# A change to a kernel

A Trainium2 kernel in Tile. Each change is traced through the code before it is run; then its result is given, and at the end why.

## The kernel

This version passes the check below. Parts that the changes do not touch are left out, as marked.

~~~python
from contextlib import ExitStack
import concourse.bass as bass
import concourse.tile as tile
from concourse import mybir
from concourse._compat import with_exitstack
from concourse.masks import make_identity
F32 = mybir.dt.float32
BF16 = mybir.dt.bfloat16
I32 = mybir.dt.int32
AF = mybir.ActivationFunctionType
OP = mybir.AluOpType
AX = mybir.AxisListType
PE = mybir.EngineType.PE
P = 128
N = 3125
D = 128
E = 53125
NB = (N + P - 1) // P
NP = NB * P
TAIL = N - (NB - 1) * P
BANK = 512
BPB = BANK // P
NCH = (NB + BPB - 1) // BPB
EP = 125
EC = E // EP
NT = (E + NB * (P - 1)) // P
NT = (NT + 7) // 8 * 8
REC = 4
GRP = 8
RB = 2 * BANK
EPS = 1e-5
W = 16
TE = (E + P - 1) // P
# ... lines 34 to 40 stand in the diff
PADDST = 4095
@with_exitstack
def any_order(ctx: ExitStack, tc: tile.TileContext, a: dict, out: bass.AP):
    nc = tc.nc
    R8 = a["L1_gnn_W"].shape[0]
    R16, NBASE = a["L2_gnn_comp"].shape
    NL = a["L0_gnn_W1"].shape[0]
    DE = a["edge_attr_32"].shape[1]
    const = ctx.enter_context(tc.tile_pool(name="const", bufs=1))
    dram = ctx.enter_context(tc.tile_pool(name="dram", bufs=1, space=bass.MemoryType.DRAM))
    psum = ctx.enter_context(tc.tile_pool(name="psum", bufs=1, space=bass.MemoryType.PSUM))
    PS = psum.tile([P, NCH, BANK], F32, name="PS")
    acc = PS.rearrange("p k c -> p (k c)")
    aux = psum.tile([P, BANK], F32, name="aux")
    slots = dram.tile([P * NT, REC], F32, name="slots")
    xtab = [dram.tile([NP, D], F32, name=f"xtab{l}") for l in range(NL)]
# ... lines 57 to 59 left out
    ident = const.tile([P, P], F32, name="ident")
    make_identity(nc, ident)
    iota_row = const.tile([P, P], F32, name="iota_row")
    nc.gpsimd.iota(iota_row, pattern=[[1, P]], base=0, channel_multiplier=0,
                   allow_small_or_imprecise_dtypes=True)
    iota_p = const.tile([P, 1], F32, name="iota_p")
    nc.gpsimd.iota(iota_p, pattern=[[0, 1]], base=0, channel_multiplier=1,
                   allow_small_or_imprecise_dtypes=True)
    zeros = const.tile([P, BANK], F32, name="zeros")
    nc.vector.memset(zeros, 0.0)
    ones = const.tile([P, P], F32, name="ones")
    nc.vector.memset(ones, 1.0)
    eps = const.tile([P, 1], F32, name="eps")
    nc.vector.memset(eps, EPS)
    x_sb = const.tile([P, NB, D], F32, name="x_sb")
    xT = const.tile([P, NP], F32, name="xT")
    dl = const.tile([P, NT], F32, name="dl")
    srcI = const.tile([P, NT], I32, name="srcI")
# ... lines 78 to 84 left out
    def load(name, shape, src):
        t = const.tile(shape, src.dtype, name=name)
        nc.scalar.dma_start(t, src)
        return t
    def row(ap, n):
        return bass.AP(tensor=ap.tensor, offset=ap.offset, ap=[[0, P], [1, n]])
    with tc.tile_pool(name="bins", bufs=1) as bp:
        raw = {}
        for n_, eng in (("dst", nc.sync), ("src", nc.scalar), ("edge_type_8", nc.sync), ("edge_type_16", nc.scalar)):
            raw[n_] = bp.tile([EP, EC], I32, name=f"raw_{n_}")
# ... lines 95 to 105 left out
        nc.vector.tensor_scalar(blkI, raw["dst"], 7, None, op0=OP.arith_shift_right)
        blk = bp.tile([EP, EC], F32, name="blk")
        nc.vector.tensor_copy(blk, blkI)
        dstf = bp.tile([EP, EC], F32, name="dstf")
        nc.vector.tensor_copy(dstf, raw["dst"])
        nc.vector.tensor_copy(meta[:, :, 0], raw["src"])
        nc.vector.scalar_tensor_tensor(meta[:, :, 1], blk, -float(P), dstf, op0=OP.mult, op1=OP.add)
        nc.vector.tensor_copy(meta[:, :, 2], raw["edge_type_8"])
        nc.vector.tensor_copy(meta[:, :, 3], raw["edge_type_16"])
# ... lines 115 to 122 left out
        before = bp.tile([P, P], F32, name="before")
        nc.vector.tensor_scalar(before, iota_row, iota_p, None, op0=OP.is_gt)
# ... lines 125 to 134 left out
        base = bp.tile([P, NB], F32, name="base")
# ... lines 136 to 148 left out
        nc.vector.scalar_tensor_tensor(rowI, posI, float(NT), tileI, op0=OP.mult, op1=OP.add)
# ... lines 150 to 156 left out
        nc.gpsimd.iota(iota_t, pattern=[[1, NT]], base=0, channel_multiplier=0,
                       allow_small_or_imprecise_dtypes=True)
# ... lines 159 to 164 left out
        W1 = load("W1", [P, NL, D], a["L0_gnn_W1"].rearrange("l i o -> i l o"))
        W2 = load("W2", [P, NL, D], a["L0_gnn_W2"].rearrange("l i o -> i l o"))
        with nc.allow_non_contiguous_dma(reason="a few columns"):
            b1 = load("b1", [P, NL], a["L0_gnn_b1"].rearrange("l o -> o l"))
            compT = load("compT", [NBASE, R16], a["L2_gnn_comp"].rearrange("r b -> b r"))
        b2 = load("b2", [P, NL * D], row(a["L0_gnn_b2"], NL * D))
        rW = load("rW", [P, R8, D], a["L1_gnn_W"].rearrange("r i o -> i r o"))
        root = load("root", [P, D], a["L1_gnn_root"])
# ... lines 173 to 184 left out
        gloop = load("gloop", [P, D], a["L3_gnn_loop_weight"])
# ... lines 186 to 198 left out
    gat = ctx.enter_context(tc.tile_pool(name="gat", bufs=8))
    ohp = ctx.enter_context(tc.tile_pool(name="ohp", bufs=6))
    big = ctx.enter_context(tc.tile_pool(name="big", bufs=1))
    wk = ctx.enter_context(tc.tile_pool(name="wk", bufs=2))
    bases = ctx.enter_context(tc.tile_pool(name="bases", bufs=1))
    def blocks(j):
        b0 = j * BPB
        return b0, min(BPB, NB - b0)
# ... lines 207 to 211 left out
        _, v = nc.values_load_multi_w_load_instructions(
            boff[0:1, which, t0:t0 + GRP], engines=[PE], min_val=0, max_val=most,
            skip_runtime_bounds_check_because="a count of at most NB - 1 blocks, times a constant")
        return v
    def gather(dst, table, idx):
        nc.gpsimd.indirect_dma_start(out=dst, out_offset=None, in_=table,
                                     in_offset=bass.IndirectOffsetOnAxis(ap=idx, axis=0))
    def aggregate(table, idx, weight=None, feature_major=False, beside=None):
# ... lines 220 to 223 left out
                xg = gat.tile([P, D], F32, name="xg")
# ... lines 225 to 238 left out
        off = offsets(t0, 1, (NB - 1) * R8)
# ... lines 240 to 243 left out
        off = offsets(t0, 1, (NB - 1) * R8)
# ... lines 245 to 254 left out
        ws = wk.tile([P, GRP, R8], F32, name="ws")
# ... lines 256 to 258 left out
    def layer_norm(r, dst, nb):
        s = wk.tile([P, BPB], F32, name="ln_s")
        nc.vector.tensor_reduce(s[:, :nb], r, AX.X, OP.add)
        nc.vector.tensor_scalar(s[:, :nb], s[:, :nb], 1.0 / D, None, op0=OP.mult)
        nc.vector.tensor_tensor(r, r, s[:, :nb].unsqueeze(2).to_broadcast([P, nb, D]), OP.subtract)
        sq = wk.tile([P, BPB, D], F32, name="ln_sq")
        nc.scalar.activation(sq[:, :nb, :], r, AF.Square)
        v = wk.tile([P, BPB], F32, name="ln_v")
        nc.vector.tensor_reduce(v[:, :nb], sq[:, :nb, :], AX.X, OP.add)
        nc.scalar.activation(v[:, :nb], v[:, :nb], AF.Sqrt, bias=eps, scale=1.0 / D)
        nc.vector.reciprocal(v[:, :nb], v[:, :nb])
        nc.vector.tensor_tensor(dst, r, v[:, :nb].unsqueeze(2).to_broadcast([P, nb, D]), OP.mult)
    def transpose_x(j):
        b0, nb = blocks(j)
        for k in range(nb):
            nc.tensor.transpose(PS[:, j, k * P:(k + 1) * P], x_sb[:, b0 + k, :], ident)
        nc.scalar.copy(xT[:, b0 * P:(b0 + nb) * P], PS[:, j, :nb * P])
    def residual(j):
        b0, nb = blocks(j)
# ... lines 278 to 283 left out
        rows = table.rearrange("(n r) o -> n (r o)", r=w.shape[1])
# ... lines 285 to 291 left out
                to = wk.tile([P, RB], F32, name="to", bufs=2)
# ... lines 293 to 298 left out
    wrel = const.tile([P, R16, D], F32, name="wrel")
    def relation_weights():
        oc = D // 8
        for o0 in range(0, D, oc):
            ws = bases.tile([NBASE, D, oc], F32, name="wsrc")
            nc.sync.dma_start(ws, a["L2_gnn_weight"][:, :, o0:o0 + oc])
            for o in range(oc):
                nc.tensor.matmul(aux[:, o * R16:(o + 1) * R16], ws[:, :, o], compT, start=True, stop=True)
            nc.vector.tensor_copy(wrel[:, :, o0:o0 + oc], aux[:, :oc * R16].rearrange("p (o r) -> p r o", r=R16))
    nc.tensor.matmul(aux[:, :NB * R8], zeros[:, :P], zeros[:, :NB * R8], start=True, stop=False,
                     skip_group_check=True)
    hT = big.tile([P, NP], F32, name="hT")
    yT = big.tile([P, NP], F32, name="yT")
    cur = x_sb
    for l in range(NL):
# ... lines 314 to 316 left out
        aggregate(a["x"] if l == 0 else xtab[l - 1][:, :], srcI, feature_major=True,
                  beside=(count, means, None)[min(l, 2)])
# ... lines 319 to 325 left out
        new = big.tile([P, NB, D], F32, name="xl", bufs=2)
# ... lines 327 to 343 left out
        cur = new
# ... lines 345 to 351 left out
        b0, nb = blocks(j)
# ... lines 353 to 360 left out
    for n_, idx in (("xs", esrc), ("xd", edst)):
# ... lines 362 to 375 left out
    nc.scalar.activation(alpha, alpha, AF.Sigmoid, bias=ab2[:R16, :])
    nc.tensor.matmul(aux[:, :R16], alpha.to_broadcast([R16, P]), ident[:R16, :R16], start=True, stop=True)
    nc.vector.tensor_tensor(wrel, wrel, aux[:, :R16].unsqueeze(2).to_broadcast([P, R16, D]), OP.mult)
    u_sb = big.tile([P, NP], F32, name="hT")
    for j in range(NCH):
        b0, nb = blocks(j)
# ... lines 382 to 390 left out
        b0, nb = blocks(j)
# ... lines 392 to 399 left out
    def gated(to, ps):
        nc.vector.tensor_tensor(to, ps, gbias, OP.add)
        pr = wk.tile([P, RB], F32, name="pr", bufs=1)
# ... lines 403 to 409 left out
    relation_table(gW, g8, gated)
    for b in range(NB):
        nc.tensor.matmul(acc[:, b * P:(b + 1) * P], xT[:, b * P:(b + 1) * P], gloop, start=b % BPB == 0, stop=False,
                         skip_group_check=True)
    aggregate(g8[:, :], t8I)
    for j in range(NCH):
        b0, nb = blocks(j)
        r = residual(j)
        y = wk.tile([P, BPB, D], F32, name="y", bufs=2)
        layer_norm(r[:, :nb], y[:, :nb], nb)
        full = min(nb, NB - 1 - b0)
        if full:
            nc.sync.dma_start(out[b0 * P:(b0 + full) * P, :].rearrange("(b p) d -> p b d", p=P), y[:, :full])
# ... lines 423 to 428 stand in the diff
    R16, NBASE = a["L2_gnn_comp"].shape
# ... lines 430 to 461 stand in the diff
    ab1 = load("ab1", [1, D], a["L2_gnn_attn_b1"].rearrange("(a o) -> a o", a=1))
    aw2 = load("aw2", [P, D], row(a["L2_gnn_attn_w2"], D))
    ab2 = load("ab2", [P, 1], row(a["L2_gnn_attn_b2"], 1))
    upd = load("upd", [P, D], a["L2_gnn_update"])
    gW = load("gW", [P, R8, D], a["L3_gnn_W"].rearrange("r i o -> i r o"))
# ... lines 467 to 514 stand in the diff
            skip_runtime_bounds_check_because="offsets are held between zero and the most by the arithmetic that makes them")
        return v
    def gather(dst, table, idx):
        nc.gpsimd.indirect_dma_start(out=dst, out_offset=None, in_=table,
                                     in_offset=bass.IndirectOffsetOnAxis(ap=idx, axis=0))
    def one_hot(n, key, name, bufs=6):
        oh = ohp.tile([P, n], F32, name=name, bufs=bufs)
        nc.vector.tensor_scalar(oh, iota[:, :n], key, None, op0=OP.is_equal)
        return oh
    def last_tile(b):
# ... lines 525 to 608 stand in the diff
        b = 0
        for t in range(TE):
            while nextk < NSB and t == first_tile(nextk * SBB):
                s = big.tile([P, (SBN + 2 * W) * R16], F32, name="sums", bufs=2)
# ... lines 613 to 618 stand in the diff
                of = {k: values(shift[0:1, k, t:t + len(group)], (SBN + W) * nr)
                      for k in range(NSB) if any(first_tile(k * SBB) <= u <= last_tile(min(NB, (k + 1) * SBB) - 1) for u in group)}
                if gated or count:
                    oc = values(offs[0:1, t:t + len(group)], N - 1)
            xg = gat.tile([P, GX], F32, name="xg")
            gather(xg[:, :width], table, srcI[:, t:t + 1])
            if gated:
                rg = wk.tile([P, R8], F32, name="rg", bufs=4)
                nc.vector.scalar_tensor_tensor(rg, iota[:, :R8], et8[:, t:t + 1], xg[:, D:GX],
                                               op0=OP.is_equal, op1=OP.mult)
                g = wk.tile([P, 1], F32, name="g", bufs=4)
                nc.vector.tensor_reduce(g, rg, AX.X, OP.add)
                oh = ohp.tile([P, W * nr], F32, name=f"oh{nr}")
# ... lines 632 to 636 left out
            ps = psum.tile([P, TE], F32, name="pw", bufs=3)
# ... lines 638 to 641 left out
            if gated or count:
                pc = ps[:R8, 2 * P:2 * P + W]
                nc.tensor.matmul(pc, rg, one_hot(W, dlr[:, t:t + 1], "ohw"), start=True, stop=True)
                w = cnt[:, bass.ds(oc[t % GRP], W)]
                nc.vector.tensor_tensor(w, pc, w, OP.add)
            while b < NB and t == last_tile(b):
                k = b // SBB
                at = W + (b - k * SBB) * P
                finish(b, sums[k][:, at * nr:(at + P) * nr].rearrange("p (d r) -> p r d", r=nr))
                b += 1
    def by_relation(b, s, w, nr, first):
        pb = psum.tile([P, D], F32, name="pb", bufs=2)
        first(pb)
        for r in range(nr):
            nc.tensor.matmul(pb, s[:, r, :], w[:, r, :], start=False, stop=r == nr - 1)
        return pb
    def residual(b, pb):
# ... lines 659 to 665 stand in the diff
        ci = wk.tile([R8, P], F32, name="ci")
        nc.vector.tensor_scalar(ci, cnt[:, blk], 1.0, None, op0=OP.max)
        nc.vector.reciprocal(ci, ci)
        pr = psum.tile([P, 2 * BANK], F32, name="pr", bufs=1)
        for r in range(R8):
            nc.tensor.matmul(pr[:, r * P:(r + 1) * P], sel[:, r, :], ci, start=True, stop=True)
# ... lines 672 to 684 stand in the diff
    nc.vector.tensor_copy(eaT, pt[:2 * DE, :R16])
# ... lines 686 to 692 stand in the diff
        nc.vector.tensor_copy(gT, pt[:, :R16])
        ends.append(gT)
    pb = psum.tile([P, D], F32, name="pb", bufs=2)
    nc.tensor.matmul(pb[:R16, :D], ends[0], aw1s, start=True, stop=False)
    nc.tensor.matmul(pb[:R16, :D], ends[1], aw1d, start=False, stop=False)
    nc.tensor.matmul(pb[:R16, :D], eaT, aw1e, start=False, stop=False)
    nc.tensor.matmul(pb[:R16, :D], ones[0:1, :R16], ab1, start=False, stop=True)
    eh = const.tile([R16, D], F32, name="f_eh")
    nc.vector.scalar_tensor_tensor(eh, pb[:R16, :D], 0.0, aw2[:R16, :], op0=OP.max, op1=OP.mult)
    alpha = const.tile([R16, 1], F32, name="f_alpha")
    nc.vector.tensor_reduce(alpha, eh, AX.X, OP.add)
    nc.scalar.activation(alpha, alpha, AF.Sigmoid, bias=ab2[:R16, :])
    pt = psum.tile([P, P], F32, name="pt", bufs=1)
    nc.tensor.matmul(pt[:, :R16], alpha.to_broadcast([R16, P]), ident[:R16, :R16], start=True, stop=True)
    nc.vector.tensor_tensor(wrel, wrel, pt[:, :R16].unsqueeze(2).to_broadcast([P, R16, D]), OP.mult)
    V = const.tile([P, R8], F32, name="f_V")
    gconst = const.tile([P, R8], F32, name="f_gconst")
    for h in range(0, R8, BPB):
        gbias = wk.tile([P, BANK], F32, name="hT", bufs=2)
        nc.scalar.dma_start(gbias, row(a["L3_gnn_bias_term"][h:h + BPB], BANK))
        ggw = wk.tile([P, BANK], F32, name="yT", bufs=2)
        nc.scalar.dma_start(ggw, row(a["L3_gnn_gate_weight"][h:h + BPB], BANK))
        nc.vector.tensor_tensor(gbias, gbias, ggw, OP.mult)
        nc.vector.tensor_reduce(gconst[:, h:h + BPB], gbias.rearrange("p (r o) -> p r o", o=D), AX.X, OP.add)
        nc.vector.tensor_tensor(ggw, gW[:, h:h + BPB, :].rearrange("p r o -> p (r o)"), ggw, OP.mult)
        nc.vector.tensor_reduce(V[:, h:h + BPB], ggw.rearrange("p (r o) -> p r o", o=D), AX.X, OP.add)
# ... lines 719 to 748 stand in the diff
@with_exitstack
# ... lines 750 to 781 stand in the diff
            lasts = bass.AP(tensor=e.tensor, offset=e.offset + P - 1, ap=[[1, 1], [P, FULL]])
# ... lines 783 to 792 stand in the diff
        nc.vector.tensor_sub(span, hi, lo)
        nc.vector.tensor_scalar(bad[:, 1, :], span, float(W - 1), None, op0=OP.is_gt)
        nc.vector.tensor_scalar(bad[:, 2, :FULL], span[:, :FULL], 1.0, None, op0=OP.is_lt)
        drift = tmp.tile([1, TE], F32, name="drift")
        nc.gpsimd.iota(drift, pattern=[[1, TE]], base=0, channel_multiplier=0,
                       allow_small_or_imprecise_dtypes=True)
# ... lines 799 to 804 stand in the diff
        nc.vector.tensor_reduce(found, inner, AX.XY, OP.add)
        rows = tmp.tile([1, 1], F32, name="rows")
        nc.vector.tensor_reduce(rows, bad, AX.XY, OP.add)
# ... lines 808 to 817 stand in the diff
        any_order(tc, a, out)
_INS = ['x', 'src', 'dst', 'edge_attr_32', 'edge_attr_32_n2', 'edge_type_16', 'edge_type_8',
        'L0_gnn_W1', 'L0_gnn_b1', 'L0_gnn_W2', 'L0_gnn_b2', 'L1_gnn_W', 'L1_gnn_root', 'L1_gnn_bias',
        'L2_gnn_weight', 'L2_gnn_comp', 'L2_gnn_attn_w1', 'L2_gnn_attn_b1', 'L2_gnn_attn_w2', 'L2_gnn_attn_b2',
        'L2_gnn_update', 'L3_gnn_W', 'L3_gnn_bias_term', 'L3_gnn_gate_weight', 'L3_gnn_gate_bias',
        'L3_gnn_loop_weight']
def kernel(**inputs):
    import numpy as _np
    import concourse.bacc as _bacc
# ... lines 827 to 838 left out
~~~

## The check

Each version is built for the chip and then run in the instruction-level simulator with its race detector on. The run must end, and the outputs must be finite and agree with the reference within bounds. A version can fail by a data race, a semaphore race, a deadlock, NaN or inf, wrong values, a read of memory that it has not written, or a refusal by the build. The simulator fills memory that was never written with NaN and refuses most reads of bytes that still belong to an earlier tile. Tile gives a tile its slot at its first write; tiles of one tag take their slots in the order in which the code first writes them, while other ready work may be reordered; a deadlock over slots is found when the kernel is built. The race detector takes semaphore waits and drains, with what follows from them, as order. Queue order serves between TensorE's matmuls and transposes, except in the row-tile case below; on another engine it does not order a compute instruction's write after an earlier compute instruction's read, whatever the distance. It also counts as data races, when nothing orders them, two engines on one PSUM bank and 32-partition quadrant, reads included; two matmuls from different row tiles of one tiling mode into one bank and quadrant; and two Pool instructions in which different Q7 cores both read or both write the same 16 partitions, the cores being counted from each operand's start partition. A wait on an engine's compute instruction covers its earlier compute instructions. Most reads of SBUF or PSUM bytes last written under another tensor's name are refused, padding included.

## Change 1, to the kernel above

~~~diff
--- before.py
+++ after.py
@@ -34,7 +34,11 @@
 FULL = TE - 1
 LASTN = E - FULL * P
 QR = TE // 4
-SBB = 3
+F16 = mybir.dt.float16
+WK = W + 1
+NK = NB * WK
+GIN_A = 2048
+SBB = 4
 NSB = (NB + SBB - 1) // SBB
 SBN = SBB * P
 DRIFT = 44.0
@@ -423,6 +427,198 @@
         if full < nb:
             nc.sync.dma_start(out[(NB - 1) * P:, :], y[:TAIL, full])
 @with_exitstack
+def gin_layers(ctx: ExitStack, tc: tile.TileContext, a: dict, pre: dict, outer: ExitStack, eps, srcI, xtab):
+    nc = tc.nc
+    NL = a["L0_gnn_W1"].shape[0]
+    ident, keys, lo, hi = (pre[k] for k in ("ident", "keys", "lo", "hi"))
+    dram = ctx.enter_context(tc.tile_pool(name="g_dram", bufs=1, space=bass.MemoryType.DRAM))
+    psum = ctx.enter_context(tc.tile_pool(name="g_psum", bufs=1, space=bass.MemoryType.PSUM))
+    big = ctx.enter_context(tc.tile_pool(name="g_big", bufs=1, side="right"))
+    wk = ctx.enter_context(tc.tile_pool(name="g_wk", bufs=1, side="right"))
+    xsd = [dram.tile([NP, 3, D], BF16, name=f"xsd{l}") for l in range(NL - 1)]
+    sup = [(0, GIN_A), (GIN_A, N)]
+    AT = [big.tile([P, NB, c1 - c0 + 2 * W], BF16, name=f"AT{k}") for k, (c0, c1) in enumerate(sup)]
+    xs = [big.tile([P, BPB if j < NCH - 1 else NB - BPB * (NCH - 1), 3, D], BF16, name=f"xs{j}") for j in range(NCH)]
+    nc.vector.memset(xs[NCH - 1], 0.0)
+    b1 = wk.tile([P, NL], F32, name="b1")
+    with nc.allow_non_contiguous_dma(reason="a few columns"):
+        nc.scalar.dma_start(b1, a["L0_gnn_b1"].rearrange("l o -> o l"))
+    def cols(j):
+        c0 = j * BANK
+        c1 = min(N, c0 + BANK)
+        k = 0 if c0 < GIN_A else 1
+        return c0, c1 - c0, k, c0 - sup[k][0] + W
+    def last_tile(c1):
+        return min(TE - 1, int((c1 + DRIFT) * E / (N * P)))
+    def first_tile(c0):
+        return max(0, int((c0 - DRIFT - W) * E / (N * P)))
+    def values(rowap, engine, most):
+        _, v = nc.values_load_multi_w_load_instructions(
+            rowap, engines=[engine], min_val=0, max_val=most,
+            skip_runtime_bounds_check_because="offsets are held between zero and the most by the arithmetic that makes them")
+        return v
+    def split(xn, to, nb, rows=P):
+        for i in range(3):
+            if i < 2:
+                nc.scalar.copy(to[:rows, :nb, i, :], xn[:rows, :nb, :])
+                nc.vector.tensor_tensor(xn[:rows, :nb, :], xn[:rows, :nb, :], to[:rows, :nb, i, :], OP.subtract)
+            else:
+                nc.vector.tensor_copy(to[:rows, :nb, i, :], xn[:rows, :nb, :])
+    def blocks(j):
+        b0 = j * BPB
+        return b0, min(BPB, NB - b0)
+    def first_parts(j):
+        b0, nb = blocks(j)
+        xn = wk.tile([P, BPB, D], F32, name="xn")
+        rows = P if b0 + nb < NB else TAIL
+        nc.sync.dma_start(xn[:rows, :nb, :], a["x"][b0 * P:b0 * P + (nb - 1) * P + rows, :].rearrange(
+            "(b p) d -> p b d", p=rows))
+        split(xn, xs[j], nb, rows)
+    def add_self(k):
+        c0, c1 = sup[k]
+        for b in range(c0 // P, (c1 + P - 1) // P):
+            m = min(P, N - b * P)
+            o = AT[k][:, b, b * P - c0 + W:b * P - c0 + W + m]
+            nc.vector.tensor_tensor(o, o, identh[:, :m], OP.add)
+    W1, W2, b2 = {}, {}, {}
+    def weights(l):
+        W1[l] = wk.tile([P, D], F32, name="W1", bufs=2)
+        nc.scalar.dma_start(W1[l], a["L0_gnn_W1"][l])
+        W2[l] = wk.tile([P, D], F32, name="W2", bufs=2)
+        nc.scalar.dma_start(W2[l], a["L0_gnn_W2"][l])
+        b2[l] = wk.tile([P, D], F32, name="b2", bufs=2)
+        ap = a["L0_gnn_b2"][l]
+        nc.scalar.dma_start(b2[l], bass.AP(tensor=ap.tensor, offset=ap.offset, ap=[[0, P], [1, D]]))
+    def dense(l, j, sp_pool, finish):
+        c0, n, k, at = cols(j)
+        b0, nb = blocks(j)
+        acc = psum.tile([P, BANK], F32, name="acc", bufs=2)
+        for s in range(NB):
+            for i in range(3):
+                nc.tensor.matmul(acc[:, :n], xs[s // BPB][:, s % BPB, i, :], AT[k][:, s, at:at + n],
+                                 start=s == 0 and i == 0, stop=s == NB - 1 and i == 2)
+        hT = wk.tile([P, BANK], F32, name="hT")
+        nc.vector.tensor_copy(hT[:, :n], acc[:, :n])
+        pr = psum.tile([P, 2, BANK], F32, name="pr", bufs=1)
+        nc.tensor.matmul(pr[:, 0, :n], W1[l], hT[:, :n], start=True, stop=True)
+        yT = wk.tile([P, BANK], F32, name="yT")
+        nc.scalar.activation(yT[:, :n], pr[:, 0, :n], AF.Relu, bias=b1[:, l:l + 1])
+        rows = P if nb > 1 else n
+        for q in range(nb):
+            nc.tensor.matmul(pr[:rows, 1, q * P:(q + 1) * P], yT[:, q * P:q * P + rows], W2[l], start=True, stop=True)
+        xn = wk.tile([P, BPB, D], F32, name="xn")
+        nc.vector.tensor_tensor(xn[:rows, :nb, :], pr[:rows, 1, :nb * D].rearrange("p (q d) -> p q d", d=D),
+                                b2[l][:rows].unsqueeze(1).to_broadcast([rows, nb, D]), OP.add)
+        finish(l, j, xn, rows, nb)
+    sp_ctx = ExitStack()
+    sp_pool = sp_ctx.enter_context(tc.tile_pool(name="g_parts", bufs=1, side="right"))
+    def keep(l, j, xn, rows, nb):
+        b0 = j * BPB
+        sp = sp_pool.tile([P, BPB, 3, D], BF16, name="sp")
+        split(xn, sp, nb, rows)
+        nc.sync.dma_start(xsd[l][b0 * P:b0 * P + (nb - 1) * P + rows].rearrange("(b p) i d -> p b i d", p=rows),
+                          sp[:rows, :nb])
+    def back(l):
+        for j in range(NCH):
+            b0, nb = blocks(j)
+            rows = P if b0 + nb < NB else TAIL
+            (nc.sync, nc.scalar)[j % 2].dma_start(xs[j][:rows, :nb], xsd[l][b0 * P:b0 * P + (nb - 1) * P + rows].rearrange(
+                "(b p) i d -> p b i d", p=rows))
+    weights(0)
+    with tc.tile_pool(name="g_build", bufs=1) as bp, tc.tile_pool(name="g_hot", bufs=4) as hots:
+        places = bp.tile([P, 2, TE], F32, name="places")
+        nc.sync.dma_start(places, keys[:, :2, :])
+        srcmod, keyb = places[:, 0, :], places[:, 1, :]
+        nc.scalar.dma_start(srcI, pre["srcs"][:, :])
+        iotah = bp.tile([P, NK], F16, name="iotah")
+        nc.gpsimd.iota(iotah, pattern=[[1, NK]], base=0, channel_multiplier=0, allow_small_or_imprecise_dtypes=True)
+        identh = bp.tile([P, P], BF16, name="identh")
+        nc.vector.tensor_copy(identh, ident)
+        regs = bp.tile([65, TE], I32, name="regs")
+        row = bp.tile([1, TE], F32, name="row")
+        for k, (c0, c1) in enumerate(sup):
+            nc.vector.tensor_scalar(row, lo, float(W - c0), 0.0, op0=OP.add, op1=OP.max)
+            nc.vector.tensor_scalar(regs[32 * k:32 * k + 1, :], row, float(c1 - c0 + W), None, op0=OP.min)
+        offs = [regs[32 * k:32 * k + 1, :] for k in range(2)]
+        sto = regs[64:65, :]
+        nc.vector.memset(row, 0.0)
+        nc.vector.tensor_sub(row[:, 1:], hi[:, :FULL], lo[:, :FULL])
+        nc.vector.tensor_scalar(row[:, 1:], row[:, 1:], -float(W), None, op0=OP.add)
+        same = bp.tile([1, TE], F32, name="same")
+        nc.vector.memset(same, 0.0)
+        nc.vector.tensor_tensor(same[:, 1:], lo[:, 1:], hi[:, :FULL], OP.is_equal)
+        nc.vector.tensor_tensor(row, row, same, OP.mult)
+        nc.vector.tensor_scalar(sto, row, float(W), None, op0=OP.add)
+        old = None
+        done = 0
+        for t in range(TE):
+            if t % GRP == 0:
+                n = min(GRP, TE - t)
+                og = {k: values(offs[k][:, t:t + n], mybir.EngineType.Activation, c1 - c0 + W)
+                      for k, (c0, c1) in enumerate(sup)
+                      if any(first_tile(c0) <= u <= last_tile(c1) for u in range(t, t + n))}
+                sg = values(sto[:, t:t + n], PE, W)
+            if t % 24 == 12 and t // 24 < NCH:
+                first_parts(t // 24)
+            ohs = hots.tile([P, P], BF16, name="ohs")
+            nc.vector.tensor_scalar(ohs, iotah[:, :P], srcmod[:, t:t + 1], None, op0=OP.is_equal)
+            ohk = hots.tile([P, NK], BF16, name="ohk", bufs=3)
+            nc.vector.tensor_scalar(ohk, iotah, keyb[:, t:t + 1], None, op0=OP.is_equal)
+            ps = psum.tile([P, NK], F32, name="pa", bufs=3)
+            nc.tensor.matmul(ps, ohs, ohk, start=True, stop=t == 0)
+            ps3 = ps.rearrange("p (s w) -> p s w", w=WK)
+            if t > 0:
+                nc.tensor.matmul(ps3[:, :, 0:1], old[0], old[1].rearrange("p (s w) -> p s w", w=WK)[:, :, bass.ds(sg[t % GRP], 1)],
+                                 start=False, stop=True)
+            old = (ohs, ohk)
+            for k, (c0, c1) in enumerate(sup):
+                if first_tile(c0) <= t <= last_tile(c1):
+                    nc.scalar.copy(AT[k][:, :, bass.ds(og[k][t % GRP], W)], ps3[:, :, :W])
+            if done == 0 and t == last_tile(GIN_A):
+                add_self(0)
+                for j in range(NCH):
+                    if cols(j)[2] == 0:
+                        dense(0, j, sp_pool, keep)
+                        done += 1
+        add_self(1)
+    for j in range(done, NCH):
+        dense(0, j, sp_pool, keep)
+    for l in range(1, NL - 1):
+        weights(l)
+        back(l - 1)
+        for j in range(NCH):
+            dense(l, j, sp_pool, keep)
+    sp_ctx.close()
+    l = NL - 1
+    weights(l)
+    back(l - 1)
+    x_pool = outer.enter_context(tc.tile_pool(name="f_x", bufs=1))
+    x_sb = x_pool.tile([P, NB, D], F32, name="x_sb")
+    nc.vector.memset(x_sb[:, NB - 1, :], 0.0)
+    nc.sync.dma_start(x_sb[:, :NB - 1, :], a["x"][:(NB - 1) * P, :].rearrange("(b p) d -> p b d", p=P))
+    nc.sync.dma_start(x_sb[:TAIL, NB - 1, :], a["x"][(NB - 1) * P:, :])
+    def norm(l, j, xn, rows, nb):
+        b0 = j * BPB
+        o = x_sb[:rows, b0:b0 + nb, :]
+        nc.vector.tensor_tensor(xn[:rows, :nb, :], xn[:rows, :nb, :], o, OP.add)
+        layer_norm(nc, wk, eps, xn[:rows, :nb, :], o, rows, nb)
+        nc.sync.dma_start(xtab[b0 * P:b0 * P + (nb - 1) * P + rows, :].rearrange("(b p) d -> p b d", p=rows), o)
+    for j in range(NCH):
+        dense(l, j, None, norm)
+    return x_sb
+def layer_norm(nc, wk, eps, r, dst, rows, nb):
+    s = wk.tile([P, BPB], F32, name="ln_s", bufs=2)[:rows, :nb]
+    nc.vector.tensor_reduce(s, r, AX.X, OP.add)
+    nc.vector.tensor_scalar(s, s, 1.0 / D, None, op0=OP.mult)
+    nc.vector.tensor_tensor(r, r, s.unsqueeze(2).to_broadcast([rows, nb, D]), OP.subtract)
+    v = wk.tile([P, BPB], F32, name="ln_v", bufs=2)[:rows, :nb]
+    for k in range(nb):
+        sq = wk.tile([P, D], F32, name="ln_sq", bufs=2)
+        nc.scalar.activation(sq[:rows], r[:, k, :], AF.Square, accum_out=v[:, k:k + 1])
+    nc.scalar.activation(v, v, AF.Sqrt, bias=eps[:rows], scale=1.0 / D)
+    nc.vector.reciprocal(v, v)
+    nc.vector.tensor_tensor(dst, r, v.unsqueeze(2).to_broadcast([rows, nb, D]), OP.mult)
+@with_exitstack
 def in_order(ctx: ExitStack, tc: tile.TileContext, a: dict, out: bass.AP, pre: dict):
     nc = tc.nc
     R8 = a["L1_gnn_W"].shape[0]
@@ -430,32 +626,37 @@
     NL = a["L0_gnn_W1"].shape[0]
     DE = a["edge_attr_32"].shape[1]
     GX = D + R8
-    const = ctx.enter_context(tc.tile_pool(name="f_const", bufs=1))
+    ident, iota, ones, keys, lo = (pre[k] for k in ("ident", "iota", "ones", "keys", "lo"))
     dram = ctx.enter_context(tc.tile_pool(name="f_dram", bufs=1, space=bass.MemoryType.DRAM))
+    xtab = [dram.tile([NP, D], F32, name=f"fx{l}") for l in range(2)]
+    gtab = dram.tile([NP, GX], F32, name="gtab")
+    own = ctx.enter_context(tc.tile_pool(name="f_own", bufs=1))
+    eps = own.tile([P, 1], F32, name="f_eps")
+    nc.vector.memset(eps, EPS)
+    srcI = own.tile([P, TE], I32, name="f_srcI")
+    x_sb = gin_layers(tc, a, pre, ctx, eps, srcI, xtab[0])
+    const = ctx.enter_context(tc.tile_pool(name="f_const", bufs=1, side="right"))
     psum = ctx.enter_context(tc.tile_pool(name="f_psum", bufs=1, space=bass.MemoryType.PSUM))
-    wk = ctx.enter_context(tc.tile_pool(name="f_wk", bufs=3))
-    gat = ctx.enter_context(tc.tile_pool(name="f_gat", bufs=24))
-    ohp = ctx.enter_context(tc.tile_pool(name="f_ohp", bufs=6))
-    xtab = [dram.tile([NP, D], F32, name=f"fx{l}") for l in range(NL + 1)]
-    gtab = dram.tile([NP, GX], F32, name="gtab")
-    ident, iota, ones = pre["ident"], pre["iota"], pre["ones"]
-    eps = const.tile([P, 1], F32, name="f_eps")
-    nc.vector.memset(eps, EPS)
+    wk = ctx.enter_context(tc.tile_pool(name="f_wk", bufs=3, side="right"))
+    gat = ctx.enter_context(tc.tile_pool(name="f_gat", bufs=24, side="right"))
+    ohp = ctx.enter_context(tc.tile_pool(name="f_ohp", bufs=6, side="right"))
+    big = ctx.enter_context(tc.tile_pool(name="f_sums", bufs=1, side="right"))
+    edges = const.tile([P, 4, TE], F32, name="edges")
+    nc.sync.dma_start(edges, keys[:, 2:, :])
+    dlr, key8, key16, et8 = (edges[:, i, :] for i in range(4))
+    offs = const.tile([1, TE], I32, name="f_offs")
+    nc.vector.tensor_copy(offs, lo)
+    shift = const.tile([1, NSB, TE], I32, name="f_shift")
     def load(name, shape, src):
         t = const.tile(shape, src.dtype, name="f_" + name)
         nc.scalar.dma_start(t, src)
         return t
     def row(ap, n):
         return bass.AP(tensor=ap.tensor, offset=ap.offset, ap=[[0, P], [1, n]])
-    W1 = load("W1", [P, NL, D], a["L0_gnn_W1"].rearrange("l i o -> i l o"))
-    W2 = load("W2", [P, NL, D], a["L0_gnn_W2"].rearrange("l i o -> i l o"))
-    with nc.allow_non_contiguous_dma(reason="a few columns"):
-        b1 = load("b1", [P, NL], a["L0_gnn_b1"].rearrange("l o -> o l"))
-        compT = load("compT", [NBASE, R16], a["L2_gnn_comp"].rearrange("r b -> b r"))
-    b2 = load("b2", [P, NL * D], row(a["L0_gnn_b2"], NL * D))
     rW = load("rW", [P, R8, D], a["L1_gnn_W"].rearrange("r i o -> i r o"))
     root = load("root", [P, D], a["L1_gnn_root"])
     rbias = load("rbias", [1, D], a["L1_gnn_bias"].rearrange("(a o) -> a o", a=1))
+    comp = load("comp", [P, R16 * NBASE], row(a["L2_gnn_comp"], R16 * NBASE))
     aw1s = load("aw1s", [P, D], a["L2_gnn_attn_w1"][0:D, :])
     aw1d = load("aw1d", [P, D], a["L2_gnn_attn_w1"][D:2 * D, :])
     aw1e = load("aw1e", [2 * DE, D], a["L2_gnn_attn_w1"][2 * D:2 * D + 2 * DE, :])
@@ -467,48 +668,22 @@
     gb8 = load("gb8", [R8, D], a["L3_gnn_bias_term"])
     ggb = load("ggb", [P, R8], row(a["L3_gnn_gate_bias"], R8))
     gloop = load("gloop", [P, D], a["L3_gnn_loop_weight"])
+    bases = load("bases", [P, NBASE, D], a["L2_gnn_weight"].rearrange("b i o -> i b o"))
     esrc = load("esrc", [R16, 1], a["src"][0:R16].rearrange("(p o) -> p o", o=1))
     edst = load("edst", [R16, 1], a["dst"][0:R16].rearrange("(p o) -> p o", o=1))
     ea = const.tile([R16, 2 * DE], F32, name="f_ea")
     nc.scalar.dma_start(ea[:, :DE], a["edge_attr_32"][0:R16, :])
     nc.scalar.dma_start(ea[:, DE:], a["edge_attr_32_n2"][0:R16, :])
-    x_sb = const.tile([P, NB, D], F32, name="f_x")
-    nc.vector.memset(x_sb[:, NB - 1, :], 0.0)
-    nc.sync.dma_start(x_sb[:, :NB - 1, :], a["x"][:(NB - 1) * P, :].rearrange("(b p) d -> p b d", p=P))
-    nc.sync.dma_start(x_sb[:TAIL, NB - 1, :], a["x"][(NB - 1) * P:, :])
-    xT = const.tile([P, NP], F32, name="f_xT")
+    sel = const.tile([R8, R8, P], F32, name="f_sel")
+    nc.vector.tensor_copy(sel, ident[:R8, :R8].unsqueeze(2).to_broadcast([R8, R8, P]))
     cnt = const.tile([R8, NP + W], F32, name="f_cnt")
     gts = const.tile([P, NB, R8], F32, name="f_gts")
-    srcI = const.tile([P, TE], I32, name="f_srcI")
-    dlr = const.tile([P, TE], F32, name="f_dlr")
-    key8 = const.tile([P, TE], F32, name="f_key8")
-    key16 = const.tile([P, TE], F32, name="f_key16")
-    et8 = const.tile([P, TE], F32, name="f_et8")
-    offs = const.tile([1, TE], I32, name="f_offs")
-    shift = const.tile([1, NSB, TE], I32, name="f_shift")
-    with tc.tile_pool(name="f_pre", bufs=1) as pp:
-        f, lo = pre["f"], pre["lo"]
-        rel = pp.tile([QR, 4, P], F32, name="rel")
-        nc.vector.tensor_tensor(rel, f["dst"], f["dst"][:, :, 0:1].to_broadcast([QR, 4, P]), OP.subtract)
-        k8 = pp.tile([QR, 4, P], F32, name="k8")
-        nc.vector.scalar_tensor_tensor(k8, rel, float(R8), f["edge_type_8"], op0=OP.mult, op1=OP.add)
-        k16 = pp.tile([QR, 4, P], F32, name="k16")
-        nc.vector.scalar_tensor_tensor(k16, rel, float(R16), f["edge_type_16"], op0=OP.mult, op1=OP.add)
-        for n, (rows, dst) in enumerate(((f["src"], srcI), (rel, dlr), (k8, key8), (k16, key16),
-                                         (f["edge_type_8"], et8))):
-            ps = psum.tile([P, TE], F32, name="pw", bufs=3)
-            for k in range(4):
-                nc.tensor.transpose(ps[:, k * QR:(k + 1) * QR], rows[:, k, :], ident[:QR, :QR])
-            (nc.vector.tensor_copy if n % 2 == 0 else nc.scalar.copy)(dst, ps)
-        nc.vector.tensor_copy(offs, lo)
+    wrel = const.tile([P, R16, D], F32, name="f_wrel")
     def shifts(nr):
         for k in range(NSB):
             sh = wk.tile([1, TE], F32, name="sh", bufs=2)
-            nc.vector.tensor_scalar(sh, pre["lo"], float(W - k * SBN), 0.0, op0=OP.add, op1=OP.max)
+            nc.vector.tensor_scalar(sh, lo, float(W - k * SBN), 0.0, op0=OP.add, op1=OP.max)
             nc.vector.tensor_scalar(shift[:, k, :], sh, float(SBN + W), float(nr), op0=OP.min, op1=OP.mult)
-    def blocks(j):
-        b0 = j * BPB
-        return b0, min(BPB, NB - b0)
     def values(rowap, most):
         _, v = nc.values_load_multi_w_load_instructions(
             rowap, engines=[mybir.EngineType.DVE], min_val=0, max_val=most,
@@ -525,84 +700,22 @@
         return min(TE - 1, int((128.0 * (b + 1) + DRIFT) * E / (N * P)))
     def first_tile(b):
         return max(0, int((128.0 * b - DRIFT - W) * E / (N * P)))
-    def layer_norm(r, dst, nb):
-        s = wk.tile([P, BPB], F32, name="ln_s")
-        nc.vector.tensor_reduce(s[:, :nb], r, AX.X, OP.add)
-        nc.vector.tensor_scalar(s[:, :nb], s[:, :nb], 1.0 / D, None, op0=OP.mult)
-        nc.vector.tensor_tensor(r, r, s[:, :nb].unsqueeze(2).to_broadcast([P, nb, D]), OP.subtract)
-        v = wk.tile([P, BPB], F32, name="ln_v")
-        for k in range(nb):
-            sq = wk.tile([P, D], F32, name="ln_sq")
-            nc.scalar.activation(sq, r[:, k, :], AF.Square, accum_out=v[:, k:k + 1])
-        nc.scalar.activation(v[:, :nb], v[:, :nb], AF.Sqrt, bias=eps, scale=1.0 / D)
-        nc.vector.reciprocal(v[:, :nb], v[:, :nb])
-        nc.vector.tensor_tensor(dst, r, v[:, :nb].unsqueeze(2).to_broadcast([P, nb, D]), OP.mult)
-    def transpose_x(b):
+    def norm(r, b):
+        layer_norm(nc, wk, eps, r, x_sb[:, b:b + 1, :], P, 1)
+    def xT(b):
         pt = psum.tile([P, P], F32, name="pt", bufs=1)
         nc.tensor.transpose(pt, x_sb[:, b, :], ident)
-        nc.scalar.copy(xT[:, b * P:(b + 1) * P], pt)
-    wrel = const.tile([P, R16, D], F32, name="f_wrel")
-    def relation_weights():
-        oc = D // 4
-        with tc.tile_pool(name="bases", bufs=1) as bases:
-            for o0 in range(0, D, oc):
-                ws = bases.tile([NBASE, D, oc], F32, name="wsrc")
-                nc.sync.dma_start(ws, a["L2_gnn_weight"][:, :, o0:o0 + oc])
-                pr = psum.tile([P, 2 * BANK], F32, name="pr", bufs=1)
-                for o in range(oc):
-                    nc.tensor.matmul(pr[:, o * R16:(o + 1) * R16], ws[:, :, o], compT, start=True, stop=True)
-                nc.vector.tensor_copy(wrel[:, :, o0:o0 + oc], pr[:, :oc * R16].rearrange("p (o r) -> p r o", r=R16))
-    relation_weights()
-    big_ctx = ExitStack()
-    big = big_ctx.enter_context(tc.tile_pool(name="f_gin", bufs=1))
-    for l in range(NL):
-        acc = big.tile([P, NP + W], F32, name="acc")
-        nc.vector.memset(acc, 0.0)
-        table = a["x"] if l == 0 else xtab[l - 1][:, :]
-        cur = x_sb if l == 0 else prev
-        nxt = big.tile([P, NB, D], F32, name="xl", bufs=2)
-        j = 0
-        for t in range(TE):
-            if t % GRP == 0:
-                off = values(offs[0:1, t:t + GRP], N - 1)
-            xg = gat.tile([P, GX], F32, name="xg")
-            gather(xg[:, :D], table, srcI[:, t:t + 1])
-            ps = psum.tile([P, TE], F32, name="pw", bufs=3)
-            nc.tensor.matmul(ps[:, :W], xg[:, :D], one_hot(W, dlr[:, t:t + 1], "ohw"), start=True, stop=True)
-            w = acc[:, bass.ds(off[t % GRP], W)]
-            nc.vector.tensor_tensor(w, ps[:, :W], w, OP.add)
-            while j < NCH and t == last_tile(min(NB, (j + 1) * BPB) - 1):
-                b0, nb = blocks(j)
-                c = slice(b0 * P, (b0 + nb) * P)
-                n = nb * P
-                pr = psum.tile([P, 2 * BANK], F32, name="pr", bufs=1)
-                for k in range(nb):
-                    nc.tensor.transpose(pr[:, k * P:(k + 1) * P], cur[:, b0 + k, :], ident)
-                hT = wk.tile([P, BANK], F32, name="hT", bufs=2)
-                nc.vector.tensor_tensor(hT[:, :n], pr[:, :n], acc[:, c], OP.add)
-                nc.tensor.matmul(pr[:, BANK:BANK + n], W1[:, l, :], hT[:, :n], start=True, stop=True)
-                yT = wk.tile([P, BANK], F32, name="yT", bufs=2)
-                nc.scalar.activation(yT[:, :n], pr[:, BANK:BANK + n], AF.Relu, bias=b1[:, l:l + 1])
-                for k in range(nb):
-                    nc.tensor.matmul(pr[:, k * P:(k + 1) * P], yT[:, k * P:(k + 1) * P], W2[:, l, :],
-                                     start=True, stop=True)
-                nc.vector.tensor_tensor(nxt[:, b0:b0 + nb, :], pr[:, :n].rearrange("p (k d) -> p k d", d=D),
-                                        b2[:, l * D:(l + 1) * D].unsqueeze(1).to_broadcast([P, nb, D]), OP.add)
-                if l == NL - 1:
-                    nc.vector.tensor_add(nxt[:, b0:b0 + nb, :], nxt[:, b0:b0 + nb, :], x_sb[:, b0:b0 + nb, :])
-                    layer_norm(nxt[:, b0:b0 + nb, :], x_sb[:, b0:b0 + nb, :], nb)
-                    for k in range(nb):
-                        transpose_x(b0 + k)
-                    nc.sync.dma_start(xtab[l].rearrange("(b p) d -> p b d", p=P)[:, b0:b0 + nb, :],
-                                      x_sb[:, b0:b0 + nb, :])
-                else:
-                    nc.sync.dma_start(xtab[l].rearrange("(b p) d -> p b d", p=P)[:, b0:b0 + nb, :],
-                                      nxt[:, b0:b0 + nb, :])
-                j += 1
-        prev = nxt
-    big_ctx.close()
-    big = ctx.enter_context(tc.tile_pool(name="f_sums", bufs=1))
-    def relational(table, width, nr, key, finish, gated=False, count=False):
+        t = wk.tile([P, P], F32, name="xT", bufs=2)
+        nc.scalar.copy(t, pt)
+        return t
+    def relation_weights(r):
+        for b in range(NBASE):
+            c = comp[:, r * NBASE + b:r * NBASE + b + 1]
+            if b == 0:
+                nc.vector.tensor_scalar(wrel[:, r, :], bases[:, b, :], c, None, op0=OP.mult)
+            else:
+                nc.vector.scalar_tensor_tensor(wrel[:, r, :], bases[:, b, :], c, wrel[:, r, :], op0=OP.mult, op1=OP.add)
+    def relational(table, width, nr, key, finish, gated=False, count=False, beside=None):
         shifts(nr)
         sums = {}
         nextk = 0
@@ -613,6 +726,8 @@
                 nc.vector.memset(s[:, :(SBN + 2 * W) * nr], 0.0)
                 sums[nextk] = s
                 nextk += 1
+            if beside is not None:
+                beside(t)
             mine = [k for k in range(NSB) if first_tile(k * SBB) <= t <= last_tile(min(NB, (k + 1) * SBB) - 1)]
             if t % GRP == 0:
                 group = range(t, min(t + GRP, TE))
@@ -659,7 +774,6 @@
         r = wk.tile([P, 1, D], F32, name="res", bufs=4)
         nc.vector.scalar_tensor_tensor(r[:, 0, :], pb, 0.0, x_sb[:, b, :], op0=OP.max, op1=OP.add)
         return r
-    sel = pre["sel"]
     nc.vector.memset(cnt, 0.0)
     def finish1(b, s):
         blk = slice(b * P, (b + 1) * P)
@@ -672,13 +786,13 @@
         sc = wk.tile([P, R8, P], F32, name="sc", bufs=1)
         nc.vector.tensor_tensor(sc, s, pr.rearrange("p (r d) -> p r d", d=P), OP.mult)
         def first(pb):
-            nc.tensor.matmul(pb, xT[:, blk], root, start=True, stop=False)
+            nc.tensor.matmul(pb, xT(b), root, start=True, stop=False)
             nc.tensor.matmul(pb, ones[0:1, :], rbias, start=False, stop=False)
         r = residual(b, by_relation(b, sc, rW, R8, first))
-        layer_norm(r, x_sb[:, b:b + 1, :], 1)
-        transpose_x(b)
-        nc.sync.dma_start(xtab[NL][b * P:(b + 1) * P, :], x_sb[:, b, :])
-    relational(xtab[NL - 1][:, :], D, R8, key8, finish1, count=True)
+        norm(r, b)
+        nc.sync.dma_start(xtab[1][b * P:(b + 1) * P, :], x_sb[:, b, :])
+    relational(xtab[0][:N, :], D, R8, key8, finish1, count=True,
+               beside=lambda t: relation_weights(t // 16 - 4) if t % 16 == 0 and 0 <= t // 16 - 4 < R16 else None)
     eaT = const.tile([2 * DE, R16], F32, name="f_eaT")
     pt = psum.tile([P, P], F32, name="pt", bufs=1)
     nc.tensor.transpose(pt[:2 * DE, :R16], ea, ident[:R16, :R16])
@@ -686,7 +800,7 @@
     ends = []
     for n_, idx in (("xs", esrc), ("xd", edst)):
         g = const.tile([R16, D], F32, name="f_" + n_)
-        gather(g, xtab[NL][:, :], idx)
+        gather(g, xtab[1][:, :], idx)
         gT = const.tile([P, R16], F32, name="f_" + n_ + "T")
         pt = psum.tile([P, P], F32, name="pt", bufs=1)
         nc.tensor.transpose(pt[:, :R16], g, ident[:R16, :R16])
@@ -719,30 +833,31 @@
     nc.vector.tensor_add(gconst, gconst, ggb)
     def finish2(b, s):
         blk = slice(b * P, (b + 1) * P)
+        xt = xT(b)
         pd = psum.tile([P, P], F32, name="pt", bufs=1)
         nc.tensor.matmul(pd, ones[:R8, :], cnt[:, blk], start=True, stop=True)
         xd = wk.tile([P, P], F32, name="xd", bufs=2)
-        nc.vector.tensor_tensor(xd, xT[:, blk], pd, OP.mult)
+        nc.vector.tensor_tensor(xd, xt, pd, OP.mult)
         r = residual(b, by_relation(b, s, wrel, R16, lambda pb: nc.tensor.matmul(pb, xd, upd, start=True, stop=False)))
-        layer_norm(r, x_sb[:, b:b + 1, :], 1)
-        transpose_x(b)
+        norm(r, b)
+        xt = xT(b)
         pg = psum.tile([P, P], F32, name="pt", bufs=1)
-        nc.tensor.matmul(pg[:, :R8], xT[:, blk], V, start=True, stop=True)
+        nc.tensor.matmul(pg[:, :R8], xt, V, start=True, stop=True)
         nc.vector.tensor_tensor(gts[:, b, :], pg[:, :R8], gconst, OP.add)
         nc.scalar.activation(gts[:, b, :], gts[:, b, :], AF.Sigmoid)
         rows = gtab[b * P:(b + 1) * P, :]
         nc.sync.dma_start(rows[:, :D], x_sb[:, b, :])
         nc.sync.dma_start(rows[:, D:GX], gts[:, b, :])
-    relational(xtab[NL][:, :], D, R16, key16, finish2)
+    relational(xtab[1][:, :], D, R16, key16, finish2)
     nc.vector.memset(cnt, 0.0)
     def finish3(b, s):
         blk = slice(b * P, (b + 1) * P)
         def first(pb):
-            nc.tensor.matmul(pb, xT[:, blk], gloop, start=True, stop=False)
+            nc.tensor.matmul(pb, xT(b), gloop, start=True, stop=False)
             nc.tensor.matmul(pb, cnt[:, blk], gb8, start=False, stop=False)
         r = residual(b, by_relation(b, s, gW, R8, first))
         y = wk.tile([P, 1, D], F32, name="y", bufs=2)
-        layer_norm(r, y, 1)
+        layer_norm(nc, wk, eps, r, y, P, 1)
         m = min(P, N - b * P)
         nc.sync.dma_start(out[b * P:b * P + m, :], y[:m, 0, :])
     relational(gtab[:, :], GX, R8, key8, finish3, gated=True)
@@ -750,32 +865,29 @@
 def gnn_kernel(ctx: ExitStack, tc: tile.TileContext, a: dict, out: bass.AP):
     nc = tc.nc
     pp = ctx.enter_context(tc.tile_pool(name="pre", bufs=1))
+    dram = ctx.enter_context(tc.tile_pool(name="pre_dram", bufs=1, space=bass.MemoryType.DRAM))
     R8 = a["L1_gnn_W"].shape[0]
-    keep = pp
-    lo = keep.tile([1, TE], F32, name="lo")
-    f = {}
+    R16 = a["L2_gnn_comp"].shape[0]
+    keys = dram.tile([P, 6, TE], F32, name="keys")
+    srcs = dram.tile([P, TE], I32, name="srcs")
+    lo = pp.tile([1, TE], F32, name="lo")
+    hi = pp.tile([1, TE], F32, name="hi")
+    flag = pp.tile([1, 1], I32, name="flag")
+    ident = pp.tile([P, P], F32, name="p_ident")
+    iota = pp.tile([P, 2 * P], F32, name="p_iota")
+    ones = pp.tile([P, P], F32, name="p_ones")
     with (tc.tile_pool(name="pre_psum", bufs=1, space=bass.MemoryType.PSUM) as psum,
           tc.tile_pool(name="pre_tmp", bufs=1) as tmp):
-        ident = pp.tile([P, P], F32, name="p_ident")
-        make_identity(nc, ident)
-        iota = pp.tile([P, 2 * P], F32, name="p_iota")
-        nc.gpsimd.iota(iota, pattern=[[1, 2 * P]], base=0, channel_multiplier=0,
-                       allow_small_or_imprecise_dtypes=True)
-        ones = pp.tile([P, P], F32, name="p_ones")
-        nc.vector.memset(ones, 1.0)
-        sel = pp.tile([R8, R8, P], F32, name="p_sel")
-        nc.vector.tensor_copy(sel, ident[:R8, :R8].unsqueeze(2).to_broadcast([R8, R8, P]))
-        lohi = tmp.tile([1, 2, TE], I32, name="lohi")
+        raw = {}
         for n, (name, pad) in enumerate((("dst", PADDST), ("src", 0), ("edge_type_8", 0), ("edge_type_16", 0))):
             eng = (nc.sync, nc.scalar)[n % 2]
-            r = tmp.tile([QR, 4, P], I32, name="raw_" + name)
+            r = raw[name] = tmp.tile([QR, 4, P], I32, name="raw_" + name)
             nc.vector.memset(r[96:QR, 3, :], pad)
             e = a[name]
             eng.dma_start(r[:, :3, :], e[:3 * QR * P].rearrange("(k q p) -> q k p", q=QR, p=P))
             eng.dma_start(r[:QR - 1, 3, :], e[3 * QR * P:FULL * P].rearrange("(q p) -> q p", p=P))
             eng.dma_start(r[QR - 1:QR, 3, :LASTN], e[FULL * P:].rearrange("(q p) -> q p", q=1))
-            f[name] = keep.tile([QR, 4, P], F32, name="f_" + name)
-            nc.vector.tensor_copy(f[name], r)
+        lohi = tmp.tile([1, 2, TE], I32, name="lohi")
         e = a["dst"]
         with nc.allow_non_contiguous_dma(reason="the tiles' first and last destinations"):
             firsts = bass.AP(tensor=e.tensor, offset=e.offset, ap=[[1, 1], [P, TE]])
@@ -783,10 +895,17 @@
             nc.sync.dma_start(lohi[:, 0, :], firsts)
             nc.scalar.dma_start(lohi[:, 1, :FULL], lasts)
             nc.scalar.dma_start(lohi[:, 1, FULL:], e[E - 1:E].rearrange("(a o) -> a o", a=1))
-        hi = tmp.tile([1, TE], F32, name="hi")
+        make_identity(nc, ident)
+        nc.gpsimd.iota(iota, pattern=[[1, 2 * P]], base=0, channel_multiplier=0,
+                       allow_small_or_imprecise_dtypes=True)
+        nc.vector.memset(ones, 1.0)
+        f = {}
+        for name in raw:
+            f[name] = tmp.tile([QR, 4, P], F32, name="f_" + name)
+            nc.vector.tensor_copy(f[name], raw[name])
         nc.vector.tensor_copy(lo, lohi[:, 0, :])
         nc.vector.tensor_copy(hi, lohi[:, 1, :])
-        bad = tmp.tile([1, 5, TE], F32, name="bad")
+        bad = tmp.tile([1, 8, TE], F32, name="bad")
         nc.vector.memset(bad, 0.0)
         nc.vector.tensor_tensor(bad[:, 0, :FULL], hi[:, :FULL], lo[:, 1:], OP.is_gt)
         span = tmp.tile([1, TE], F32, name="span")
@@ -799,6 +918,11 @@
         nc.vector.scalar_tensor_tensor(drift, drift, -float(N * P) / E, lo, op0=OP.mult, op1=OP.add)
         nc.vector.tensor_scalar(bad[:, 3, :], drift, DRIFT, None, op0=OP.is_gt)
         nc.vector.tensor_scalar(bad[:, 4, :], drift, -DRIFT, None, op0=OP.is_lt)
+        step = tmp.tile([1, TE], F32, name="step")
+        nc.vector.tensor_sub(step[:, :FULL], lo[:, 1:], lo[:, :FULL])
+        nc.vector.tensor_scalar(bad[:, 5, :FULL], step[:, :FULL], float(W), None, op0=OP.is_gt)
+        nc.vector.tensor_scalar(bad[:, 6, :1], lo[:, :1], 0.0, None, op0=OP.is_gt)
+        nc.vector.tensor_scalar(bad[:, 7, :1], lo[:, FULL:], float(N - W), None, op0=OP.is_lt)
         inner = tmp.tile([QR, 4, P - 1], F32, name="inner")
         nc.vector.tensor_tensor(inner, f["dst"][:, :, :P - 1], f["dst"][:, :, 1:], OP.is_gt)
         found = tmp.tile([QR, 1], F32, name="found")
@@ -808,10 +932,35 @@
         ps = psum.tile([1, 1], F32, name="ps_found")
         nc.tensor.matmul(ps, ones[:QR, 0:1], found, start=True, stop=False)
         nc.tensor.matmul(ps, ones[0:1, 0:1], rows, start=False, stop=True)
-        flag = keep.tile([1, 1], I32, name="flag")
         nc.vector.tensor_scalar(flag, ps, 0.0, None, op0=OP.is_equal)
+        rel = tmp.tile([QR, 4, P], F32, name="rel")
+        nc.vector.tensor_tensor(rel, f["dst"], f["dst"][:, :, 0:1].to_broadcast([QR, 4, P]), OP.subtract)
+        sbI = tmp.tile([QR, 4, P], I32, name="sbI")
+        nc.vector.tensor_scalar(sbI, raw["src"], 7, None, op0=OP.arith_shift_right)
+        sb = tmp.tile([QR, 4, P], F32, name="sb")
+        nc.vector.tensor_copy(sb, sbI)
+        mod = tmp.tile([QR, 4, P], F32, name="mod")
+        nc.vector.scalar_tensor_tensor(mod, sb, -float(P), f["src"], op0=OP.mult, op1=OP.add)
+        kb = tmp.tile([QR, 4, P], F32, name="kb")
+        nc.vector.scalar_tensor_tensor(kb, sb, float(WK), rel, op0=OP.mult, op1=OP.add)
+        k8 = tmp.tile([QR, 4, P], F32, name="k8")
+        nc.vector.scalar_tensor_tensor(k8, rel, float(R8), f["edge_type_8"], op0=OP.mult, op1=OP.add)
+        k16 = tmp.tile([QR, 4, P], F32, name="k16")
+        nc.vector.scalar_tensor_tensor(k16, rel, float(R16), f["edge_type_16"], op0=OP.mult, op1=OP.add)
+        turned = tmp.tile([P, 6, TE], F32, name="turned")
+        turnedI = tmp.tile([P, TE], I32, name="turnedI")
+        for n, r in enumerate((mod, kb, f["src"], rel, k8, k16, f["edge_type_8"])):
+            pt = psum.tile([P, TE], F32, name="pt", bufs=4)
+            for k in range(4):
+                nc.tensor.transpose(pt[:, k * QR:(k + 1) * QR], r[:, k, :], ident[:QR, :QR])
+            (nc.vector.tensor_copy if n % 2 == 0 else nc.scalar.copy)(
+                turnedI if n == 2 else turned[:, n - (n > 2), :], pt)
+            if n == 1:
+                nc.sync.dma_start(keys[:, :2, :], turned[:, :2, :])
+        nc.sync.dma_start(srcs[:, :], turnedI)
+        nc.scalar.dma_start(keys[:, 2:, :], turned[:, 2:, :])
     good = nc.values_load(flag[0:1, 0:1], min_val=0, max_val=1)
-    pre = {"ident": ident, "iota": iota, "ones": ones, "sel": sel, "f": f, "lo": lo}
+    pre = {"ident": ident, "iota": iota, "ones": ones, "keys": keys, "srcs": srcs, "lo": lo, "hi": hi}
     with tc.If(good > 0) as cmp:
         in_order(tc, a, out, pre)
     with cmp.Else():
~~~

### Trace

1. The hunks, in order.
 - Constants: `F16`, `WK = 17`, `NK = 425`, `GIN_A = 2048`, and `SBB` from 3 to 4.
 - `gin_layers` is new. Pools include g_dram, g_psum, g_big, g_wk, g_parts, g_build and g_hot. Tiles include bf16 count matrices `AT[0..1]` and features in three bf16 parts, `xs[0..6]`.
 - `layer_norm` becomes a shared function.
 - `in_order` takes keys from DRAM, moves pools to the right side, forms `wrel` on VectorE and drops the gather-based first layers.
 - `relational` gains `beside`, `finish1..3` call `xT(b)`, and the `relational` call with `finish1` reads `xtab[0][:N, :]`.
 - `gnn_kernel` turns the keys once, stores them in DRAM and adds `bad` rows 5 to 7.

2. Constants by hand: NB = 25, NP = 3200, TAIL = 53, NCH = 7, TE = 416, FULL = 415, LASTN = 5, QR = 104. E/(N·P) = 0.1328125.

3. Key preparation. `n - (n > 2)` sends mod, kb, rel, k8, k16, et8 to rows 0 to 5, and n = 2 goes to `turnedI`. `places` reads rows 0 and 1; `edges` reads rows 2 to 5 in the order dlr, key8, key16, et8. All six rows are written before the stores. Could padding edges hit a key? In tile 415 the pad gives rel of at least 4095 − 3124 = 971 with sb = 0, above 424, so `ohk` is zero there. PSUM: `pt` 4 banks plus `ps_found` 1.

4. Build loop. `ps` is [128 source-in-block, 25 × 17], 1700 bytes, one bank. The first matmul uses `start=True`; for t > 0 a second adds into `ps3[:, :, 0:1]`. The Trainium skill's PSUM page says a matmul without the first flag adds where the written bit is set; the first matmul set all 425 columns, and the strided output names a subset. Its `stop=True` has no effect on data. Whether the group check accepts the subset is not printed.

5. Does the carry count every edge? `sto` is hi−lo of the previous tile when `lo[t] == hi[t-1]`, else 16. Slot 16 is empty because `bad[:, 1]` holds the span to 15. A destination over three tiles would need a full tile of span 0, which `bad[:, 2]` sends to the other branch. For t = 0, `row` and `same` are zero and no carry is issued. The sum is exact.

6. `AT` is never memset; is every read column written? Windows are 16 wide, steps are held to 16 by `bad[:, 5]`, the first must start at 0 by `bad[:, 6]`, and the last at 3109 or later by `bad[:, 7]`. Zeros copied past hi are overwritten by later windows. For k = 0 the offset is lo+16, clamped at 2064, and 2064 + 16 = 2080 is the width. For k = 1 the clamp is 1093, and 1093 + 16 = 1109.
 `last_tile(2048)` is 277 and `first_tile(2048)` is 264. With drift at most 44, a tile with lo below 2048 has t ≤ 277, and one with lo above 2032 has t ≥ 265. Reads span 16..2063 and 16..1092. Columns 0..15 are never read. Closed by these bounds.

7. Registers. `regs` rows start at partitions 0, 32 and 64, legal quadrant starts; each tensor_scalar has one tensor input, so the two-input quadrant hazard does not arise. `og` holds a k whenever any tile of the group is in range, and is used only then.

8. `xs` contents. `first_parts` runs at t = 12, 36, ..., 156, before the dense calls at 277. For j = 6 only 53 rows are written, over a full memset of `xs[6]`. `AT` rows past 53 in block 24 are zero counts. No NaN enters.
 The parts are bf16, residual bf16, second residual bf16, about fp32 precision; counts are small integers, exact in bf16. `add_self(0)` covers blocks 0 to 15, `add_self(1)` 16 to 24 with m = 53 last, both while `identh` lives.

9. `dense`. For j = 6: n = 53, at = 1040, width ending at 1093. `acc` runs 75 matmuls with one start. `pr` holds two banks; bank 1 takes up to four separate products, each start/stop, so clearing bits harms nothing. Rows are 53 for j = 6 throughout. `g_psum`: pa 3 + acc 2 + pr 2 = 7 banks. Same-bank engine pairs are ordered by Tile's bank dependencies.

10. Slots. `xn`, `sp`, `hT` and `yT` are single buffers first written and finished in code order. `old` keeps one earlier `ohs`/`ohk`; pools hold 4 and 3. `weights(2)` takes slot 0 of `W1`, last read by `dense(0, ...)`, issued earlier in the code. `back(l - 1)` writes `xs` after the previous layer's readers and reads rows that `keep` stored. No circular wait appears.

11. Space in the GIN phase, in bytes per partition, rounded to 32.
 Left: pre 5408, own 1696, g_build 3328 + 864 + 256 + 3·1664 = 9440, hots 1024 + 2592 = 3616; total 20160.
 Right: AT 104000 + 55456, xs 19200, g_wk 10400, sp 3072; total 192128.
 Sum 212288, against 208 KiB = 212992 from the skill's SBUF page ("≈208 KiB usable"). It fits by a few hundred bytes. Later `f_x` (12800) takes the room of the closed 13056 on the left. `g_parts` is the top of the right stack when `sp_ctx.close()` runs, and `f_x` sits on the left, so both stacks close in order.

12. Relational phase. Sums 2 × 34816 = 69632, const about 61440 + 576·NBASE, wk about 23680, gat 13056, ohp 9792, left 19904: about 197500 + 576·NBASE. It fits up to NBASE = 26. NBASE is not printed; with 16 relations a larger basis count would be unusual.
 `f_psum`: pw 3, pb 2, pr 2, pt 1, eight banks.

13. `xT(b)` replaces a stored transpose. In `finish1` it runs before `norm`, so it sees the GIN output; `finish2` takes it before and again after `norm`; `finish3` sees the third layer. `pt` has one slot, and each use is copied out or consumed before the next is written. In `first`, the argument is evaluated before the matmul into `pb`.

14. `relation_weights(r)` runs at t = 64, 80, ..., 304, all r from 0 to 15. Column `r * NBASE + b` of the row-major comp is comp[r, b]. All end before the attention scaling of `wrel`. Is `xtab[0][:N, :]` fully written? `norm` stores 3072 + 53 = 3125 rows, and source indices stay below 3125. `x_sb` tail rows are zero from the memset. `xtab[1]` is stored for all 25 blocks.

15. Operand legality: GpSimd writes `iotah` in SBUF, and 424 is exact in fp16; `AT` is written by ScalarE from PSUM to SBUF; bf16 outputs go only to SBUF; no DMA touches PSUM. No reduction into a low-precision tile is printed.

16. Weighing. No race, unwritten read or wrong index was found. The riskiest new access is the read of never-cleared `AT` columns, closed by `bad` rows 5 to 7 with the clamps. What remains uncertain is the space margin of a few hundred bytes, the group check on the carry matmul, and the unseen NBASE. The forecast is a pass.

Verdict before the run: it passes the check (chance of passing: 77 in 100).

### Result

The version passed the check. It also gave the right result on a Trainium2 chip.

## Why change 1 passed

A near version deadlocked:

~~~text
DeadlockException: Deadlock detected!
Tile pt_18245 (needed by I-18246, InstMatmult from kernel.py::707) is waiting for a slot of tag 'pt' (without tag= or offset=, a tile's tag is its name) of pool 'f_psum' (bufs=1); all of that tag's slots are held by pt_18242.
Tile pw_18340 (needed by I-18341, InstMatmult from kernel.py::753) is waiting for a slot of tag 'pw' (without tag= or offset=, a tile's tag is its name) of pool 'f_psum' (bufs=3); all of that tag's slots are held by pw_18296, pw_18322, pw_18331.
[cut]
~~~

From that version to this one:

~~~diff
--- before.py
+++ after.py
@@ -792,5 +792,5 @@
         norm(r, b)
         nc.sync.dma_start(xtab[1][b * P:(b + 1) * P, :], x_sb[:, b, :])
-    relational(xtab[0][:, :], D, R8, key8, finish1, count=True,
+    relational(xtab[0][:N, :], D, R8, key8, finish1, count=True,
                beside=lambda t: relation_weights(t // 16 - 4) if t % 16 == 0 and 0 <= t // 16 - 4 < R16 else None)
     eaT = const.tile([2 * DE, R16], F32, name="f_eaT")
@@ -834,8 +834,9 @@
     def finish2(b, s):
         blk = slice(b * P, (b + 1) * P)
+        xt = xT(b)
         pd = psum.tile([P, P], F32, name="pt", bufs=1)
         nc.tensor.matmul(pd, ones[:R8, :], cnt[:, blk], start=True, stop=True)
         xd = wk.tile([P, P], F32, name="xd", bufs=2)
-        nc.vector.tensor_tensor(xd, xT(b), pd, OP.mult)
+        nc.vector.tensor_tensor(xd, xt, pd, OP.mult)
         r = residual(b, by_relation(b, s, wrel, R16, lambda pb: nc.tensor.matmul(pb, xd, upd, start=True, stop=False)))
         norm(r, b)
~~~

The most breakable place is the one-slot tag `pt` in `finish2`. `xT(b)` transposes into its own `pt` tile (`bufs=1`), and `pd` is another tile of that tag. The passing code evaluates `xt = xT(b)` first: the transpose fills the slot, `nc.scalar.copy(t, pt)` empties it into SBUF, and only then does the matmul write `pd`.

The near version wrote `nc.vector.tensor_tensor(xd, xT(b), pd, OP.mult)` after that matmul. `pd` then held the only slot until this multiply had read it, while the multiply needed the transpose, which needed the slot. The message fits: `pt_18245`, wanted by an `InstMatmult`, waits on `pt_18242`; line 707 is the transpose in `xT`, so the waiting tile is that transpose's and the holder fits `pd`. The waiting `pw` tile, with all three slots held, is likely a knock-on.

The rule: a tile gets its slot at its first write, tiles of one tag in code order, and the slot frees only after the holder's last use. The first two parts are the checker's stated rules; the message fits the third. The build found the cycle, so the near version gave no program for a chip; the passing version was right on one.

In `finish1` and `finish3` `xT(b)` may stay an argument, because no live `pt` tile is then held. The other line that differs, `xtab[0][:N, :]`, touches no `pt` tile.

The trace in hindsight. Step 13 decided it: "`pt` has one slot, and each use is copied out or consumed before the next is written" is true and closes the risk, but it did not spell out the cycle with `pd` in `finish2`, and step 16 ranked the `AT` columns as riskier.

Step 15: "bf16 outputs go only to SBUF" is false as worded: `keep` stores `sp` by DMA into `xsd`, a BF16 DRAM tile. Step 3's "All six rows are written before the stores" is also false as worded: the store of `keys[:, :2, :]` is issued at n = 1, before rows 2 to 5 are written; each store reads only rows already written. The recounted sum of 212288 bytes holds, against about 208 KiB.

Step 10's `weights(2)` assumed an unprinted NL. Step 12 guessed at NBASE, and its sums also assume R8 = 8, R16 = 16 and DE = 32. The pass settles the group check on the carry matmul in step 4 and the space doubts of steps 11 and 12.

To carry over. When a stored tile is replaced by a helper that takes a slot of a one-slot tag, check at every call whether another tile of that tag is already written and still to be read by the instruction that uses the helper's result. Evaluate the helper before that write.
